# A change to a kernel

A Trainium2 kernel in raw Bass. Each change is traced through the code before it is run; then its result is given, and at the end why.

## The inputs

From the reference program:

~~~python
kernel_name = 'mk_xattn_ffn_d1_seqx_r8_09ea27'
~~~

The reference program's inputs, by name, type and shape:

~~~text
x: float32 [16, 64, 256]
ctx_2048: float32 [16, 64, 256]
L0_xattn_w: float32 [256]
L0_xattn_u: float32 [256]
L0_ffn_gate_w: float32 [256, 32]
L0_ffn_w_gate: float32 [32, 256, 96]
L0_ffn_w_up: float32 [32, 256, 96]
L0_ffn_w_down: float32 [32, 96, 256]
~~~

## The kernel

This version passes the check below. Parts that the changes do not touch are left out, as marked.

~~~python
from contextlib import ExitStack
import concourse.bass as bass
from concourse import mybir
F32 = mybir.dt.float32
F32R = mybir.dt.float32r
BF16 = mybir.dt.bfloat16
ALU = mybir.AluOpType
ACT = mybir.ActivationFunctionType
AX = mybir.AxisListType
P = 128
TOP = 8
EPS = 1e-5
LIMIT = 60.0
class Chain:
    def __init__(self, engine, sem):
        self.engine, self.sem, self.count, self.turn = engine, sem, 0, None
    def add(self, instruction):
        self.count += 1
        instruction.then_inc(self.sem, 1)
        return self.count if self.turn is None else self.turn * self.per_turn + self.count
    def wait(self, value):
        self.engine.wait_ge(self.sem, value)
    def link(self, instruction):
        self.wait(self.add(instruction))
# ... lines 25 to 28 left out
        self.count += (turns - 1) * self.per_turn
        self.turn = None
class Unit:
    def __init__(self, n, tile, tiles, slot, norms, capped):
        self.n, self.tile, self.tiles, self.slot = n, tile, tiles, slot
        self.first_norm, self.second_norm = norms or (None, None)
        self.capped = capped
    def norm_slot(self, norm):
        return 3 if self.slot == 2 and norm is self.second_norm else self.slot
def program(nc, x, ctx_in, decay, bonus, gate_w, w_gate, w_up, w_down, out):
    NB, S, C = x.shape
    E, _, INTER = w_gate.shape
    T = NB * S
    TILES = T // P
    HALF = T // 2
    HT = TILES // 2
    KT = C // P
    BPT = P // S
    NT = 2
    CAP = 2 * (T * TOP // E)
    FT = E * INTER // P
    EG = 4
    GT = EG * INTER // P
    GF = EG * INTER
    QI = P // EG
    GROUPS = E // EG
    assert GT * P == GF and GT * QI == INTER and CAP >= HALF and KT == 2 and GROUPS % 2 == 0
    PART = KT * GF
# ... lines 57 to 63 left out
    with ExitStack() as stack:
        def sb(name, shape, dt=F32):
            return stack.enter_context(nc.sbuf_tensor(name, shape, dt))
        def sem(name):
            return stack.enter_context(nc.semaphore(name))
        ident = sb("ident", [P, P])
        ident_bf = sb("ident_bf", [P, P], BF16)
        ones_bf = sb("ones_bf", [P, P], BF16)
        earlier = sb("earlier", [P, P], BF16)
# ... lines 73 to 77 left out
        decay_sb = sb("decay_sb", [P, KT])
# ... lines 79 to 83 left out
        factors = [sb(f"factors{i}", [P, n * BPT * KT, S]) for i, n in enumerate((NT, 1))]
# ... lines 85 to 94 left out
        counts = sb("counts", [P, E])
        def sets(name, shape, dt=F32):
            return [sb(f"{name}{i}", shape(n), dt) for i, n in enumerate((NT, NT, 1))]
        def norm_sets(name, shape):
            return [sb(f"{name}{i}", shape(n)) for i, n in enumerate((NT, NT, 1, 1))]
        PAIRS = BPT * KT
# ... lines 101 to 105 left out
        state = sets("state", lambda n: [P, 2, n * PAIRS, S])
        inv = sets("inv", lambda n: [P, n * PAIRS, S])
        mixed = sets("mixed", lambda n: [P, KT * n * P])
        def route_sets(name, shape, dt=F32):
            return [sb(f"{name}{i}", shape(n), dt) for i, n in enumerate((HT, 1))]
        replaced = route_sets("replaced", lambda n: [P, n, E])
        first_rest = sb("first_rest", [P, HT, E])
        rank = sb("rank", [P, 1, E])
        top, neg_max = route_sets("top", lambda n: [P, n, TOP]), route_sets("neg_max", lambda n: [P, n])
        top_sum = route_sets("top_sum", lambda n: [P, 2, n])
        mask = route_sets("mask", lambda n: [P, n, E], BF16)
        parts = route_sets("parts", lambda n: [P, n, 3 * E], BF16)
        tile_hi = sb("tile_hi", [P, KT, P], F32R)
        tile_lo = sb("tile_lo", [P, KT, P], F32R)
        raw = [sb(f"raw{i}", [P, 3, PART]) for i in range(2)]
# ... lines 121 to 128 left out
        bank = [stack.enter_context(nc.psum_tensor(f"bank{i}", [P, 512], F32)) for i in range(8)]
# ... lines 130 to 136 left out
        mixed_ps = k_ps
        v_ps = [bank[1], bank[3], bank[5][:, 256:512]]
        h_ps = [bank[1], bank[3], bank[7]]
        logits_ps = [bank[4][:, 0:HT * E], bank[7][:, 256:256 + E]]
        ranks_ps = [bank[7][:, 0:(HT + 1) * E], bank[7][:, 288:288 + 2 * E]]
        parts_ps = [bank[4][:, 256:512].bitcast(BF16), bank[7][:, 384:384 + P // 2].bitcast(BF16)]
        def pairs(ps, n):
            return ps[:, 0:n * PAIRS * S].rearrange("p (b s) -> p b s", s=S)
        den_ps = [pairs(ps, n) for ps, n in zip(k_ps, (NT, NT, 1))]
        num_ps = [pairs(ps, n) for ps, n in zip(v_ps, (NT, NT, 1))]
        wts = [ps.rearrange("p (n e) -> p n e", e=E) for ps in logits_ps]
        rest = [first_rest, bank[7][:, 448:448 + E].rearrange("p (n e) -> p n e", e=E)]
        out_ps = (bank[5], bank[7])
        x_landed = [sem(f"x_landed{i}") for i in range(3)]
        ctx_landed, tile_landed = [sem(f"ctx_landed{i}") for i in range(2)], sem("tile_landed")
# ... lines 152 to 154 left out
        pool_chain, dve_chain, act_chain = sem("pool_chain"), sem("dve_chain"), sem("act_chain")
        consts_ready, settled, tables_ready = sem("consts_ready"), sem("settled"), sem("tables_ready")
        zeroed, shift_ready, factors_ready = sem("zeroed"), sem("shift_ready"), sem("factors_ready")
# ... lines 158 to 161 left out
        weights_ready, keys_ready, den_ready, inv_ready = sem("weights_ready"), sem("keys_ready"), sem("den_ready"), sem("inv_ready")
        mixed_ready, mixed_turned = sem("mixed_ready"), sem("mixed_turned")
        h_normed, h_turned, h_hi_ready, h_lo_ready = sem("h_normed"), sem("h_turned"), sem("h_hi_ready"), sem("h_lo_ready")
        logits_ready, max_ready, expd_ready = sem("logits_ready"), sem("max_ready"), sem("expd_ready")
        mask_ready, ranks_ready, parts_ready, parts_turned, route_ready = sem("mask_ready"), sem("ranks_ready"), sem("parts_ready"), sem("parts_turned"), sem("route_ready")
        h_lo_kept = sem("h_lo_kept")
        w_hi_ready, w_lo_ready = sem("w_hi_ready"), sem("w_lo_ready")
        w_turned, g_ready, u_ready, down_done = sem("w_turned"), sem("g_ready"), sem("u_ready"), sem("down_done")
        s_ready, t1_ready, t_ready, t_hi_ready, t_lo_ready = sem("s_ready"), sem("t1_ready"), sem("t_ready"), sem("t_hi_ready"), sem("t_lo_ready")
        y_copied = [sem(f"y_copied{k}") for k in range(KT)]
        y_turned, out_ready = sem("y_turned"), sem("out_ready")
        first_units = [Unit(n, NT * n, NT, n, (n, n + 3), False) for n in range(2)]
        LATER = HT
        def later(n):
            return Unit(n, n + 2, 1, 2, (n * 2, n * 2 + 1), True)
        early = Unit(2, HT, 1, 2, (2, 5), True)
        first_routed = Unit(0, 0, HT, 0, None, False)
        early_routed = Unit(1, HT, 1, 1, None, True)
        def later_routed(n):
            return Unit(n - 1, n + 2, 1, 1, None, True)
        ROUTED = 1 + LATER
        TURNS = GROUPS // 2
        STEPS = GROUPS * GT
        TURN_STEPS = 2 * GT
# ... lines 186 to 284 left out
            def turn(half, it, front, back, final=False):
                for k in range(TURN_STEPS):
                    if not final or k < TURN_STEPS - 1:
                        product_low(it * TURN_STEPS + (half * STEPS + k), k)
                    if back and k == 0:
                        power(back, back.second_norm)
                    if front and k == 0:
                        power(front, front.first_norm)
                    ahead = k // GT + 1
                    if ahead == 1 or not final:
                        split_low(ahead % 2, k % GT, it * 2 + (half * GROUPS + ahead))
                    if back and k == 2:
                        keep_low(back)
# ... lines 298 to 307 left out
        def _(act):
# ... lines 309 to 313 left out
            act.sem_inc(t_hi_ready, 1)
            act.sem_inc(silu_fetched, 1)
            chain = Chain(act, act_chain)
            def decay_factors():
                act.wait_ge(small_landed, 32)
                act.wait_ge(zeroed, 1)
                for n, table in zip((NT, 1), factors):
                    for k in range(KT):
                        rows = table[:, k * n * BPT:(k + 1) * n * BPT, 1:]
                        nc.scalar.activation(rows, rows, ACT.Exp, bias=decay_sb[:, k:k + 1]).then_inc(factors_ready, 1)
                act.wait_ge(shift_ready, 1)
                nc.scalar.activation(gain[:], near[:], ACT.Exp).then_inc(factors_ready, 1)
            def exps(u):
                act.wait_ge(k_turned if u.slot < 2 else v_turned, u.n + 1)
                per = u.tiles * BPT
                for to in (keys[u.slot], den_ps[u.slot]):
                    for k in range(KT):
                        rows = slice(k * per, (k + 1) * per)
                        last = nc.scalar.activation(to[:, rows, :], den_ps[u.slot][:, rows, :], ACT.Exp, bias=shift[:, k:k + 1])
                    if to is keys[u.slot]:
                        last.then_inc(weights_ready, 1)
                last.then_inc(keys_ready, 1)
            def norm_apply(u, src, ready, norm):
                act.wait_ge(rstd_ready, norm + 1)
                row = u.norm_slot(norm)
                for t in range(u.tiles):
                    tile = u.tile + t
                    last = nc.scalar.activation(normed[row][:, t, :], src[:, bass.ds(tile, 1), :] if u.slot == 2 else src[:, tile, :],
                                                ACT.Identity, bias=offset[row][:, t:t + 1], scale=rstd[row][:, t:t + 1])
                last.then_inc(ready, 1)
            def norm_x(u):
                act.wait_ge(x_landed[u.slot], 32 if u.slot == 0 else 16)
                norm_apply(u, x_sb, k_normed, u.first_norm)
            def norm_h(u):
                norm_apply(u, x1, h_normed, u.second_norm)
            def invert():
                for u in first_units:
                    act.wait_ge(den_ready, u.n + 1)
                    chain.link(nc.scalar.activation(inv[u.slot][:], den_ps[u.slot], ACT.Ln))
                    nc.scalar.activation(inv[u.slot][:], inv[u.slot][:], ACT.Exp, scale=-1.0).then_inc(inv_ready, 1)
            def spread_experts():
                act.wait_ge(consts_ready, 2)
                nc.scalar.activation(spread[:], expert3[:, :, None].to_broadcast([3 * E, E, QI]), ACT.Copy).then_inc(tables_ready, 1)
# ... lines 357 to 367 left out
            def route_exps(u):
                act.wait_ge(max_ready, u.n + 1)
                for t in range(u.tiles):
                    at = wts[u.slot][:, t, :]
                    last = nc.scalar.activation(at, at, ACT.Exp, bias=neg_max[u.slot][:, t:t + 1])
                last.then_inc(expd_ready, 1)
            def take_route(u):
                act.wait_ge(parts_turned, u.n + 1)
                cols = u.tiles * P
                fr = parts_ps[u.slot][0:3 * E, 0:cols]
                nc.scalar.activation(route[:, bass.ds(u.tile * P, cols)], fr, ACT.Copy).then_inc(route_ready, 1)
# ... lines 379 to 381 left out
            def split_high(slot, part, group):
                act.wait_ge(raw_landed[slot], group * 40 + (80 - slot * 40))
                if not isinstance(group, int) or group >= 2:
                    act.wait_ge(down_done, (group - 1) * GT + 2)
                nc.scalar.activation(split_view(whi, slot, part), raw_parts(slot, part), ACT.Copy).then_inc(w_hi_ready, 1)
            nc.scalar.preload_act_table_set("natural_log_exp_and_others")
            decay_factors()
            for u in first_units:
                norm_x(u)
            for u in first_units:
                exps(u)
            norm_x(early)
            act.wait_ge(gate_landed, 16)
            nc.scalar.activation(gate_hi[:], gate_sb[:], ACT.Copy).then_inc(gate_hi_ready, 1)
            for part in range(3):
                split_high(0, part, 0)
            exps(early)
            invert()
            spread_experts()
            for u in first_units:
                norm_h(u)
            for u in first_units:
                take_h(u)
            route_exps(first_routed)
            def step(n, k, between=None):
                act.wait_ge(g_ready, n + 1)
                act.wait_ge(t1_ready, n + 1)
                nc.scalar.activation(s_sb[:], g_ps(k)[:], ACT.Silu).then_inc(s_ready, 1)
                if between:
                    between()
                act.wait_ge(t_ready, n + 2)
                act.wait_ge(down_done, n + 1)
                nc.scalar.activation(t_hi[k % 2][:], t_sb[:], ACT.Copy).then_inc(t_hi_ready, 1)
            def turn(half, it, front, back, routed, before=None, first_turn=False, final=False):
                def first_step():
                    if first_turn:
                        take_route(first_routed)
                    elif before:
                        take_route(before)
                def norms():
                    norm_h(back)
                    if front:
                        norm_x(front)
                def all_exps():
                    if front:
                        exps(front)
                    route_exps(routed)
                    fetch_silu(it * 2)
                beside = {0: first_step, 1: norms, 2: lambda: take_h(back), 3: all_exps}
                if not front:
                    beside[5] = lambda: take_route(routed)
                if half == 0 and not first_turn:
                    fetch_silu(it * 2 - 1)
                for k in range(TURN_STEPS):
                    step(it * TURN_STEPS + (half * STEPS + k), k, beside.get(k) if half == 0 else None)
                    ahead = k // GT + 1
                    if ahead == 1 or not final:
                        split_high(ahead % 2, k % GT, it * 2 + (half * GROUPS + ahead))
# ... lines 440 to 456 left out
        def _(pe):
# ... lines 458 to 477 left out
            def turn_mixed(u):
                pe.wait_ge(mixed_ready, u.n + 1)
                for t in range(u.tiles):
                    for k in range(KT):
                        at = (t * KT + k) * P
                        last = nc.tensor.transpose(mixed_ps[u.slot][:, at:at + P],
                                                   mixed[u.slot][:, (k * u.tiles + t) * P:(k * u.tiles + t + 1) * P], ident[:])
                last.then_inc(mixed_turned, 1)
            def turn_h(u):
                pe.wait_ge(h_normed, u.n + 1)
                if u.slot == 2:
                    pe.wait_ge(route_ready, u.n - 1)
                for t in range(u.tiles):
                    rows = normed[u.norm_slot(u.second_norm)][:, t, :].rearrange("p (c k) -> p k c", k=KT)
                    for k in range(KT):
                        at = (k * u.tiles + t) * P
                        last = nc.tensor.transpose(h_ps[u.slot][:, at:at + P], rows[:, k, :], ident[:])
                last.then_inc(h_turned, 1)
            def logits(u):
                if u is first_routed:
                    pe.wait_ge(gate_ready, 1)
                for t in range(u.tiles):
                    if t % NT == 0:
                        pe.wait_ge(h_hi_ready, u.n + (t // NT + 1 if u is first_routed else 2))
                        pe.wait_ge(h_lo_ready, u.n + (t // NT + 1 if u is first_routed else 2))
                    if u is first_routed:
                        cols = slice((u.tile + t) * P, (u.tile + t + 1) * P)
                        hi, lo = h_hi[:, :, cols], h_lo[:, :, cols]
                    else:
                        hi, lo = tile_hi[:], tile_lo[:]
                    terms = [(a, b, k) for k in range(KT) for a, b in ((hi, gate_hi), (hi, gate_lo), (lo, gate_hi))]
                    for n, (a, b, k) in enumerate(terms):
                        last = nc.tensor.matmul(logits_ps[u.slot][:, t * E:(t + 1) * E], a[:, k, :], b[:, k, :],
                                                start=(n == 0), stop=(n == len(terms) - 1))
                last.then_inc(logits_ready, 1)
            def ranks(u):
                pe.wait_ge(mask_ready, u.n + 1)
                if u is first_routed:
                    pe.wait_ge(consts_ready, 2)
                to = ranks_ps[u.slot]
                if u.capped:
                    for t in range(u.tiles):
                        for s in range(t + 1):
                            nc.tensor.matmul(to[:, t * E:(t + 1) * E], (earlier if s == t else ones_bf)[:], mask[u.slot][:, s, :],
                                             start=(s == 0), stop=(s == t))
                for s in range(u.tiles):
                    last = nc.tensor.matmul(to[:, u.tiles * E:(u.tiles + 1) * E], ones_bf[:], mask[u.slot][:, s, :],
                                            start=(s == 0), stop=(s == u.tiles - 1))
                last.then_inc(ranks_ready, 1)
            def turn_parts(u):
                pe.wait_ge(parts_ready, u.n + 1)
                to = parts_ps[u.slot]
                for t in range(u.tiles):
                    last = nc.tensor.transpose(to[0:3 * E, t * P:(t + 1) * P], parts[u.slot][:, t, :], ident_bf[:])
                last.then_inc(parts_turned, 1)
            def project(n, half, part, slot, j, group):
                tokens = slice(half * HALF, (half + 1) * HALF)
                ps, ready = ((g_ps(j), g_ready), (u_ps(j), u_ready))[part]
                if part == 0 and (not isinstance(n, int) or n >= 2):
                    pe.wait_ge(t_ready, n)
                elif part == 1 and (not isinstance(n, int) or n >= 1):
                    pe.wait_ge(s_ready, n)
                if j == 0:
                    pe.wait_ge(w_hi_ready, group * 3 + (part + 1))
                    pe.wait_ge(w_lo_ready, group * 3 + (part + 1))
                terms = [(w, h, k) for k in range(KT) for w, h in ((whi, h_hi), (whi, h_lo), (wlo, h_hi))]
                for i, (w, h, k) in enumerate(terms):
                    last = nc.tensor.matmul(ps[:], up_weight(w, slot, part, k, j), h[:, k, tokens],
                                            start=(i == 0), stop=(i == len(terms) - 1))
                last.then_inc(ready, 1)
            def weights(n, half, group):
                pe.wait_ge(t1_ready, n + 1)
                nc.tensor.matmul(w_ps[:], spread[:].rearrange("p e i -> p (e i)")[:, bass.ds(group * P, P)],
                                 route[:, half * HALF:(half + 1) * HALF], start=True, stop=True).then_inc(w_turned, 1)
# ... lines 552 to 564 left out
            def keep_clock(count):
                for i in range(count):
                    nc.tensor.matmul(bank[7][:], zeros_bf[:, 0:P], zeros_bf[:], start=(i == 0), stop=(i == count - 1))
# ... lines 568 to 581 left out
            def turn(half, it, front, back, routed, first_turn=False, last_turn=False):
                for k in range(TURN_STEPS):
                    n = it * TURN_STEPS + (half * STEPS + k)
                    slot, j = k // GT, k % GT
                    if half or not first_turn or k:
                        project(n, half, 1, slot, j, it * 2 + (half * GROUPS + slot))
                    if first_turn and k == 0:
                        pe.wait_ge(route_ready, ROUTED if half else 1)
                        if half == 0:
                            pe.wait_ge(tables_ready, 1)
                    if j == 0:
                        weights(n, half, it * 2 + slot)
                    if half == 0 and first_turn and k == 0:
                        keep_clock(5)
                    elif k < TURN_STEPS - 1 or not last_turn:
                        project(n + 1, half, 0, (k + 1) // GT % 2, (k + 1) % GT,
                                it * 2 + (half * GROUPS + (k + 1) // GT))
# ... lines 599 to 627 left out
            keep_clock(7)
            turn_mixed(first_units[0])
            turn_mixed(first_units[1])
            keep_clock(18)
            turn_h(first_units[0])
            turn_h(first_units[1])
            keep_clock(5)
            logits(first_routed)
            project(0, 0, 0, 0, 0, 0)
            project(0, 0, 1, 0, 0, 0)
            project(1, 0, 0, 0, 1, 0)
            ranks(first_routed)
            turn_parts(first_routed)
            turn_mixed(early)
            turn(0, 0, later(3), early, early_routed, first_turn=True)
            with pe.Fori(1, TURNS - 1) as it:
# ... lines 644 to 653 left out
        def _(dve):
# ... lines 655 to 658 left out
            for table in factors:
                last = nc.vector.memset(table[:], 0.0)
            last.then_inc(zeroed, 1)
            nc.vector.memset(counts[:], 0.0)
            link(nc.vector.memset(table_in[:], 0.0))
            def settle():
                dve.sem_inc(settled, 1)
            def link_settled(instruction):
                chain.link(instruction)
                settle()
# ... lines 669 to 681 left out
            def stats_x(u):
                dve.wait_ge(x_landed[u.slot], 32 if u.slot == 0 else 16)
                norm_stats(x_sb, u)
# ... lines 685 to 689 left out
            def flat(a):
                return a.rearrange("p b s -> p (b s)")
            def by_row(a):
                return a[:].rearrange("p (b s) -> p b s", s=S)
            def sums(u):
                s = u.slot
                by_decay = factors[0 if s < 2 else 1][:]
                q, p = den_ps[s], num_ps[s]
                dve.wait_ge(v_turned, u.n + 1)
                link(nc.vector.tensor_scalar(by_row(mixed[s])[:, :, 0:1], p[:, :, 0:1], -1.0 if s < 2 else 1.0, None, ALU.mult))
                dve.wait_ge(weights_ready, u.n + 1)
                weighed = chain.add(nc.vector.tensor_tensor(p, keys[s][:], p, ALU.mult))
                dve.wait_ge(keys_ready, u.n + 1)
                dve.wait_ge(factors_ready, 2 * KT + 1)
                q_done = chain.add(nc.vector.tensor_tensor_scan(flat(state[s][:, 1]), flat(by_decay), flat(q), 0.0, ALU.mult, ALU.add))
                chain.wait(weighed)
                p_done = chain.add(nc.vector.tensor_tensor_scan(flat(state[s][:, 0]), flat(by_decay), flat(p), 0.0, ALU.mult, ALU.add))
                return q_done, p_done
            def fractions(u, q_done, p_done):
                s, per = u.slot, u.tiles * BPT
                for now, before, done in ((den_ps[s], state[s][:, 1], q_done), (num_ps[s], state[s][:, 0], p_done)):
                    chain.wait(done)
                    for k in range(KT):
                        rows = slice(k * per, (k + 1) * per)
                        last = nc.vector.scalar_tensor_tensor(out=now[:, rows, 1:], in0=now[:, rows, 1:], scalar=gain[:, k:k + 1],
                                                              in1=before[:, rows, 0:S - 1], op0=ALU.mult, op1=ALU.add)
                    if done is q_done and s < 2:
                        last.then_inc(den_ready, 1)
                    else:
                        latest = chain.add(last)
                return latest
            def invert(u, done):
                chain.wait(done)
                link(nc.vector.reciprocal(inv[u.slot][:], den_ps[u.slot]))
            def recur(u):
                return fractions(u, *sums(u))
# ... lines 726 to 730 left out
            def mix(u):
                s = u.slot
                inverse = inv[s][:]
                if s < 2:
                    dve.wait_ge(inv_ready, u.n + 1)
                    link(nc.vector.tensor_tensor(den_ps[s], den_ps[s], inverse, ALU.mult))
                    link(nc.vector.scalar_tensor_tensor(out=inverse, in0=den_ps[s], scalar=2.0, in1=inverse,
                                                        op0=ALU.subtract, op1=ALU.mult))
                nc.vector.tensor_tensor(by_row(mixed[s])[:, :, 1:], num_ps[s][:, :, 1:], inverse[:, :, 1:],
                                        ALU.mult).then_inc(mixed_ready, 1)
            def add_mixed(*units):
                for u in units:
                    dve.wait_ge(mixed_turned, u.n + 1)
                    for t in range(u.tiles):
                        y = mixed_ps[u.slot][:, t * C:(t + 1) * C].rearrange("p (k c) -> p c k", k=KT)
                        last = nc.vector.tensor_tensor(x1[:, u.tile + t, :].rearrange("p (c k) -> p c k", k=KT),
                                                       x_sb[:, u.tile + t, :].rearrange("p (c k) -> p c k", k=KT), y,
                                                       ALU.subtract if u.slot < 2 else ALU.add)
                link_settled(last)
                norm_stats(x1, *units)
            def h_low(u):
                dve.wait_ge(h_hi_ready, u.n + 1)
                cols = slice(u.tile * P, (u.tile + u.tiles) * P) if u.slot < 2 else None
                fr = h_ps[u.slot][:, 0:KT * u.tiles * P].rearrange("p (k t) -> p k t", k=KT)
                hi, lo = (h_hi[:, :, cols], h_lo[:, :, cols]) if u.slot < 2 else (tile_hi[:], tile_lo[:])
                nc.vector.tensor_tensor(lo, fr, hi.bitcast(F32), ALU.subtract).then_inc(h_lo_ready, 1)
            def largest(u):
                dve.wait_ge(logits_ready, u.n + 1)
                n = slice(0, u.tiles)
                nc.vector.tensor_reduce(neg_max[u.slot][:, n], wts[u.slot], AX.X, ALU.max, negate=True).then_inc(max_ready, 1)
            def choose(u):
                dve.wait_ge(expd_ready, u.n + 1)
                settle()
                n = slice(0, u.tiles)
                for t in range(u.tiles):
                    last = nc.vector.max(top[u.slot][:, t, :], wts[u.slot][:, t, :])
                link_settled(last)
                for t in range(u.tiles):
                    nc.vector.match_replace(out=replaced[u.slot][:, t, :], in_to_replace=top[u.slot][:, t, :],
                                            in_values=wts[u.slot][:, t, :], imm_value=-1.0)
                link(nc.vector.reduce_sum(top_sum[u.slot][:, 0, n], top[u.slot][:, n, :], AX.X))
                nc.vector.reciprocal(top_sum[u.slot][:, 1, n], top_sum[u.slot][:, 0, n])
                link(nc.vector.tensor_scalar(mask[u.slot][:, n, :], replaced[u.slot][:, n, :], 0.0, None, ALU.is_lt))
                for t in range(u.tiles):
                    last = nc.vector.scalar_tensor_tensor(out=wts[u.slot][:, t, :], in0=wts[u.slot][:, t, :],
                                                          scalar=top_sum[u.slot][:, 1, t:t + 1], in1=mask[u.slot][:, t, :],
                                                          op0=ALU.mult, op1=ALU.mult)
                last.then_inc(mask_ready, 1)
                dve.wait_ge(mask_ready, u.n + 1)
            def weigh(u):
                s, n = u.slot, slice(0, u.tiles)
                def count():
                    dve.wait_ge(ranks_ready, u.n + 1)
                    link(nc.vector.tensor_tensor(counts[:], counts[:], ranks_ps[s][:, u.tiles * E:(u.tiles + 1) * E], ALU.add))
                if u.capped:
                    dve.wait_ge(ranks_ready, u.n + 1)
                    for t in range(u.tiles):
                        last = nc.vector.tensor_tensor(rank[:, t, :], ranks_ps[s][:, t * E:(t + 1) * E], counts[:], ALU.add)
                    link(last)
                    link(nc.vector.scalar_tensor_tensor(out=wts[s][:, n, :], in0=rank[:, n, :], scalar=float(CAP),
                                                        in1=wts[s][:, n, :], op0=ALU.is_lt, op1=ALU.mult))
                    count()
                part = [parts[s][:, n, i * E:(i + 1) * E] for i in range(3)]
                first = chain.add(nc.vector.tensor_copy(part[0], wts[s][:, n, :]))
                if not u.capped:
                    count()
                chain.wait(first)
                link(nc.vector.tensor_tensor(rest[s][:, n, :], wts[s][:, n, :], part[0], ALU.subtract))
                link(nc.vector.tensor_copy(part[1], rest[s][:, n, :]))
                nc.vector.tensor_tensor(part[2], rest[s][:, n, :], part[1], ALU.subtract).then_inc(parts_ready, 1)
            for u in first_units:
                stats_x(u)
            bonus_parts()
            stats_x(early)
            recur(first_units[0])
            recur(first_units[1])
            for u in first_units:
                mix(u)
            add_mixed(*first_units)
            in_hand = recur(early)
            dve.wait_ge(gate_hi_ready, 1)
            nc.vector.tensor_tensor(gate_lo[:], gate_sb[:], gate_hi[:].bitcast(F32), ALU.subtract).then_inc(gate_ready, 1)
            invert(early, in_hand)
            for u in first_units:
                h_low(u)
            mix(early)
            largest(first_routed)
            choose(first_routed)
            weigh(first_routed)
            def step(n, k, group):
                dve.wait_ge(w_turned, group + 1)
                dve.wait_ge(s_ready, n + 1)
                dve.wait_ge(t_ready, n + 1)
                nc.vector.tensor_tensor(t1_sb[:], w_ps[:], s_sb[:], ALU.mult).then_inc(t1_ready, 1)
                dve.wait_ge(t1_ready, n + 2)
                dve.wait_ge(u_ready, n + 1)
                dve.wait_ge(t_hi_ready, n + 1)
                dve.wait_ge(t_lo_ready, n + 1)
                nc.vector.tensor_tensor(t_sb[:], u_ps(k)[:], t1_sb[:], ALU.mult).then_inc(t_ready, 1)
            def turn(half, it, front, back, routed):
                beside = {0: [(add_mixed, back), (stats_x, front)], 2: [(h_low, back), (largest, routed)],
                          3: [(choose, routed), (begin_sums, front)], 4: [(end_sums, front)],
                          5: [(mix, front), (weigh, routed)]}
                if not front:
                    beside[4] = [(weigh, routed)]
                    del beside[5]
                for k in range(TURN_STEPS):
                    step(it * TURN_STEPS + (half * STEPS + k), k, it * 2 + (half * GROUPS + k // GT))
                    for stage, u in beside.get(k, []):
                        if u:
                            stage(u)
            LINKS = 21
# ... lines 843 to 874 left out
_INS = ['x', 'ctx_2048', 'L0_xattn_w', 'L0_xattn_u', 'L0_ffn_gate_w', 'L0_ffn_w_gate', 'L0_ffn_w_up', 'L0_ffn_w_down']
_OUTS = [((16, 64, 256), 'float32')]
def kernel(**inputs):
# ... lines 878 to 883 left out
    for name in _INS:
        a = _np.ascontiguousarray(inputs[name])
        arrays[f"in_{name}_dram"] = a
        args.append(nc.dram_tensor(f"in_{name}_dram", a.shape, _mybir.dt.from_np(a.dtype), kind="ExternalInput").ap())
    for i, (shape, dtype) in enumerate(_OUTS):
        dt = _mybir.dt.from_np(_np.dtype(dtype))
        args.append(nc.dram_tensor(f"out_{i}_dram", shape, dt, kind="ExternalOutput").ap())
# ... lines 891 to 895 left out
~~~

## The check

Each version is built for the chip and then run in the instruction-level simulator with its race detector on. The run must end, and the outputs must be finite and agree with the reference within bounds. A version can fail by a data race, a semaphore race, a deadlock, NaN or inf, wrong values, a read of memory that it has not written, or a refusal by the build. The simulator fills memory that was never written with NaN and refuses most reads of bytes that still belong to an earlier tile. The race detector takes semaphore waits and drains, with what follows from them, as order. Queue order serves between TensorE's matmuls and transposes, except in the row-tile case below; on another engine it does not order a compute instruction's write after an earlier compute instruction's read, whatever the distance. It also counts as data races, when nothing orders them, two engines on one PSUM bank and 32-partition quadrant, reads included; two matmuls from different row tiles of one tiling mode into one bank and quadrant; and two Pool instructions in which different Q7 cores both read or both write the same 16 partitions, the cores being counted from each operand's start partition. A wait on an engine's compute instruction covers its earlier compute instructions. Most reads of SBUF or PSUM bytes last written under another tensor's name are refused, padding included.

## Change 1, to the kernel above

~~~diff
--- before.py
+++ after.py
@@ -29,10 +29,11 @@
         self.count += (turns - 1) * self.per_turn
         self.turn = None
 class Unit:
-    def __init__(self, n, tile, tiles, slot, norms, capped):
+    def __init__(self, n, tile, tiles, slot, norms, capped, by_log=False):
         self.n, self.tile, self.tiles, self.slot = n, tile, tiles, slot
         self.first_norm, self.second_norm = norms or (None, None)
         self.capped = capped
+        self.by_log = by_log
     def norm_slot(self, norm):
         return 3 if self.slot == 2 and norm is self.second_norm else self.slot
 def program(nc, x, ctx_in, decay, bonus, gate_w, w_gate, w_up, w_down, out):
@@ -106,15 +107,13 @@
         state = sets("state", lambda n: [P, 2, n * PAIRS, S])
         inv = sets("inv", lambda n: [P, n * PAIRS, S])
         mixed = sets("mixed", lambda n: [P, KT * n * P])
-        def route_sets(name, shape, dt=F32):
-            return [sb(f"{name}{i}", shape(n), dt) for i, n in enumerate((HT, 1))]
-        replaced = route_sets("replaced", lambda n: [P, n, E])
-        first_rest = sb("first_rest", [P, HT, E])
+        replaced = sets("replaced", lambda n: [P, n, E])
+        first_rest = [sb(f"first_rest{i}", [P, NT, E]) for i in range(2)]
         rank = sb("rank", [P, 1, E])
-        top, neg_max = route_sets("top", lambda n: [P, n, TOP]), route_sets("neg_max", lambda n: [P, n])
-        top_sum = route_sets("top_sum", lambda n: [P, 2, n])
-        mask = route_sets("mask", lambda n: [P, n, E], BF16)
-        parts = route_sets("parts", lambda n: [P, n, 3 * E], BF16)
+        top, neg_max = sets("top", lambda n: [P, n, TOP]), sets("neg_max", lambda n: [P, n])
+        top_sum = sets("top_sum", lambda n: [P, 2, n])
+        mask = sets("mask", lambda n: [P, n, E], BF16)
+        parts = sets("parts", lambda n: [P, n, 3 * E], BF16)
         tile_hi = sb("tile_hi", [P, KT, P], F32R)
         tile_lo = sb("tile_lo", [P, KT, P], F32R)
         raw = [sb(f"raw{i}", [P, 3, PART]) for i in range(2)]
@@ -137,15 +136,17 @@
         mixed_ps = k_ps
         v_ps = [bank[1], bank[3], bank[5][:, 256:512]]
         h_ps = [bank[1], bank[3], bank[7]]
-        logits_ps = [bank[4][:, 0:HT * E], bank[7][:, 256:256 + E]]
-        ranks_ps = [bank[7][:, 0:(HT + 1) * E], bank[7][:, 288:288 + 2 * E]]
-        parts_ps = [bank[4][:, 256:512].bitcast(BF16), bank[7][:, 384:384 + P // 2].bitcast(BF16)]
+        logits_ps = [bank[0][:, 0:NT * E], bank[4][:, 0:NT * E], bank[7][:, 256:256 + E]]
+        first_counts_ps = bank[7][:, 0:E]
+        ranks_ps = bank[7][:, 288:288 + 2 * E]
+        parts_ps = [*(bank[i][:, 256:256 + NT * P // 2].bitcast(BF16) for i in (0, 4)),
+                    bank[7][:, 384:384 + P // 2].bitcast(BF16)]
         def pairs(ps, n):
             return ps[:, 0:n * PAIRS * S].rearrange("p (b s) -> p b s", s=S)
         den_ps = [pairs(ps, n) for ps, n in zip(k_ps, (NT, NT, 1))]
         num_ps = [pairs(ps, n) for ps, n in zip(v_ps, (NT, NT, 1))]
         wts = [ps.rearrange("p (n e) -> p n e", e=E) for ps in logits_ps]
-        rest = [first_rest, bank[7][:, 448:448 + E].rearrange("p (n e) -> p n e", e=E)]
+        rest = [*first_rest, bank[7][:, 448:448 + E].rearrange("p (n e) -> p n e", e=E)]
         out_ps = (bank[5], bank[7])
         x_landed = [sem(f"x_landed{i}") for i in range(3)]
         ctx_landed, tile_landed = [sem(f"ctx_landed{i}") for i in range(2)], sem("tile_landed")
@@ -164,22 +165,22 @@
         h_normed, h_turned, h_hi_ready, h_lo_ready = sem("h_normed"), sem("h_turned"), sem("h_hi_ready"), sem("h_lo_ready")
         logits_ready, max_ready, expd_ready = sem("logits_ready"), sem("max_ready"), sem("expd_ready")
         mask_ready, ranks_ready, parts_ready, parts_turned, route_ready = sem("mask_ready"), sem("ranks_ready"), sem("parts_ready"), sem("parts_turned"), sem("route_ready")
-        h_lo_kept = sem("h_lo_kept")
+        h_lo_kept, counted = sem("h_lo_kept"), sem("counted")
         w_hi_ready, w_lo_ready = sem("w_hi_ready"), sem("w_lo_ready")
         w_turned, g_ready, u_ready, down_done = sem("w_turned"), sem("g_ready"), sem("u_ready"), sem("down_done")
         s_ready, t1_ready, t_ready, t_hi_ready, t_lo_ready = sem("s_ready"), sem("t1_ready"), sem("t_ready"), sem("t_hi_ready"), sem("t_lo_ready")
         y_copied = [sem(f"y_copied{k}") for k in range(KT)]
         y_turned, out_ready = sem("y_turned"), sem("out_ready")
-        first_units = [Unit(n, NT * n, NT, n, (n, n + 3), False) for n in range(2)]
+        first_units = [Unit(n, NT * n, NT, n, (n, n + 3), False, by_log=True) for n in range(2)]
         LATER = HT
         def later(n):
             return Unit(n, n + 2, 1, 2, (n * 2, n * 2 + 1), True)
-        early = Unit(2, HT, 1, 2, (2, 5), True)
-        first_routed = Unit(0, 0, HT, 0, None, False)
-        early_routed = Unit(1, HT, 1, 1, None, True)
+        early = Unit(2, HT, 1, 2, (2, 5), True, by_log=True)
+        first_routed = [Unit(n, NT * n, NT, n, None, False) for n in range(2)]
+        early_routed = Unit(2, HT, 1, 2, None, True)
         def later_routed(n):
-            return Unit(n - 1, n + 2, 1, 1, None, True)
-        ROUTED = 1 + LATER
+            return Unit(n, n + 2, 1, 2, None, True)
+        ROUTED = 2 + LATER
         TURNS = GROUPS // 2
         STEPS = GROUPS * GT
         TURN_STEPS = 2 * GT
@@ -314,13 +315,13 @@
             act.sem_inc(t_hi_ready, 1)
             act.sem_inc(silu_fetched, 1)
             chain = Chain(act, act_chain)
-            def decay_factors():
+            def decay_factors(n, table):
                 act.wait_ge(small_landed, 32)
                 act.wait_ge(zeroed, 1)
-                for n, table in zip((NT, 1), factors):
-                    for k in range(KT):
-                        rows = table[:, k * n * BPT:(k + 1) * n * BPT, 1:]
-                        nc.scalar.activation(rows, rows, ACT.Exp, bias=decay_sb[:, k:k + 1]).then_inc(factors_ready, 1)
+                for k in range(KT):
+                    rows = table[:, k * n * BPT:(k + 1) * n * BPT, 1:]
+                    nc.scalar.activation(rows, rows, ACT.Exp, bias=decay_sb[:, k:k + 1]).then_inc(factors_ready, 1)
+            def bonus_gain():
                 act.wait_ge(shift_ready, 1)
                 nc.scalar.activation(gain[:], near[:], ACT.Exp).then_inc(factors_ready, 1)
             def exps(u):
@@ -346,11 +347,10 @@
                 norm_apply(u, x_sb, k_normed, u.first_norm)
             def norm_h(u):
                 norm_apply(u, x1, h_normed, u.second_norm)
-            def invert():
-                for u in first_units:
-                    act.wait_ge(den_ready, u.n + 1)
-                    chain.link(nc.scalar.activation(inv[u.slot][:], den_ps[u.slot], ACT.Ln))
-                    nc.scalar.activation(inv[u.slot][:], inv[u.slot][:], ACT.Exp, scale=-1.0).then_inc(inv_ready, 1)
+            def invert(u):
+                act.wait_ge(den_ready, u.n + 1)
+                chain.link(nc.scalar.activation(inv[u.slot][:], den_ps[u.slot], ACT.Ln))
+                nc.scalar.activation(inv[u.slot][:], inv[u.slot][:], ACT.Exp, scale=-1.0).then_inc(inv_ready, 1)
             def spread_experts():
                 act.wait_ge(consts_ready, 2)
                 nc.scalar.activation(spread[:], expert3[:, :, None].to_broadcast([3 * E, E, QI]), ACT.Copy).then_inc(tables_ready, 1)
@@ -385,24 +385,30 @@
                     act.wait_ge(down_done, (group - 1) * GT + 2)
                 nc.scalar.activation(split_view(whi, slot, part), raw_parts(slot, part), ACT.Copy).then_inc(w_hi_ready, 1)
             nc.scalar.preload_act_table_set("natural_log_exp_and_others")
-            decay_factors()
-            for u in first_units:
-                norm_x(u)
-            for u in first_units:
-                exps(u)
+            norm_x(first_units[0])
+            decay_factors(NT, factors[0])
+            bonus_gain()
+            exps(first_units[0])
+            norm_x(first_units[1])
+            exps(first_units[1])
             norm_x(early)
+            decay_factors(1, factors[1])
             act.wait_ge(gate_landed, 16)
             nc.scalar.activation(gate_hi[:], gate_sb[:], ACT.Copy).then_inc(gate_hi_ready, 1)
-            for part in range(3):
+            invert(first_units[0])
+            exps(early)
+            for part in range(2):
                 split_high(0, part, 0)
-            exps(early)
-            invert()
+            invert(first_units[1])
+            split_high(0, 2, 0)
             spread_experts()
             for u in first_units:
                 norm_h(u)
             for u in first_units:
                 take_h(u)
-            route_exps(first_routed)
+            invert(early)
+            for u in first_routed:
+                route_exps(u)
             def step(n, k, between=None):
                 act.wait_ge(g_ready, n + 1)
                 act.wait_ge(t1_ready, n + 1)
@@ -415,7 +421,8 @@
             def turn(half, it, front, back, routed, before=None, first_turn=False, final=False):
                 def first_step():
                     if first_turn:
-                        take_route(first_routed)
+                        for u in first_routed:
+                            take_route(u)
                     elif before:
                         take_route(before)
                 def norms():
@@ -486,7 +493,9 @@
             def turn_h(u):
                 pe.wait_ge(h_normed, u.n + 1)
                 if u.slot == 2:
-                    pe.wait_ge(route_ready, u.n - 1)
+                    pe.wait_ge(route_ready, u.n)
+                    if u is early:
+                        pe.wait_ge(counted, 1)
                 for t in range(u.tiles):
                     rows = normed[u.norm_slot(u.second_norm)][:, t, :].rearrange("p (c k) -> p k c", k=KT)
                     for k in range(KT):
@@ -494,13 +503,12 @@
                         last = nc.tensor.transpose(h_ps[u.slot][:, at:at + P], rows[:, k, :], ident[:])
                 last.then_inc(h_turned, 1)
             def logits(u):
-                if u is first_routed:
+                if u is first_routed[0]:
                     pe.wait_ge(gate_ready, 1)
+                pe.wait_ge(h_hi_ready, u.n + 1)
+                pe.wait_ge(h_lo_ready, u.n + 1)
                 for t in range(u.tiles):
-                    if t % NT == 0:
-                        pe.wait_ge(h_hi_ready, u.n + (t // NT + 1 if u is first_routed else 2))
-                        pe.wait_ge(h_lo_ready, u.n + (t // NT + 1 if u is first_routed else 2))
-                    if u is first_routed:
+                    if u.slot < 2:
                         cols = slice((u.tile + t) * P, (u.tile + t + 1) * P)
                         hi, lo = h_hi[:, :, cols], h_lo[:, :, cols]
                     else:
@@ -510,20 +518,17 @@
                         last = nc.tensor.matmul(logits_ps[u.slot][:, t * E:(t + 1) * E], a[:, k, :], b[:, k, :],
                                                 start=(n == 0), stop=(n == len(terms) - 1))
                 last.then_inc(logits_ready, 1)
+            def first_counts():
+                pe.wait_ge(mask_ready, 2)
+                pe.wait_ge(consts_ready, 2)
+                chosen = [mask[slot][:, t, :] for slot in range(2) for t in range(NT)]
+                for n, m in enumerate(chosen):
+                    last = nc.tensor.matmul(first_counts_ps, ones_bf[:], m, start=(n == 0), stop=(n == len(chosen) - 1))
+                last.then_inc(ranks_ready, 1)
             def ranks(u):
                 pe.wait_ge(mask_ready, u.n + 1)
-                if u is first_routed:
-                    pe.wait_ge(consts_ready, 2)
-                to = ranks_ps[u.slot]
-                if u.capped:
-                    for t in range(u.tiles):
-                        for s in range(t + 1):
-                            nc.tensor.matmul(to[:, t * E:(t + 1) * E], (earlier if s == t else ones_bf)[:], mask[u.slot][:, s, :],
-                                             start=(s == 0), stop=(s == t))
-                for s in range(u.tiles):
-                    last = nc.tensor.matmul(to[:, u.tiles * E:(u.tiles + 1) * E], ones_bf[:], mask[u.slot][:, s, :],
-                                            start=(s == 0), stop=(s == u.tiles - 1))
-                last.then_inc(ranks_ready, 1)
+                nc.tensor.matmul(ranks_ps[:, 0:E], earlier[:], mask[u.slot][:, 0, :], start=True, stop=True)
+                nc.tensor.matmul(ranks_ps[:, E:2 * E], ones_bf[:], mask[u.slot][:, 0, :], start=True, stop=True).then_inc(ranks_ready, 1)
             def turn_parts(u):
                 pe.wait_ge(parts_ready, u.n + 1)
                 to = parts_ps[u.slot]
@@ -586,13 +591,13 @@
                     if half or not first_turn or k:
                         project(n, half, 1, slot, j, it * 2 + (half * GROUPS + slot))
                     if first_turn and k == 0:
-                        pe.wait_ge(route_ready, ROUTED if half else 1)
+                        pe.wait_ge(route_ready, ROUTED if half else 2)
                         if half == 0:
                             pe.wait_ge(tables_ready, 1)
                     if j == 0:
                         weights(n, half, it * 2 + slot)
                     if half == 0 and first_turn and k == 0:
-                        keep_clock(5)
+                        pass
                     elif k < TURN_STEPS - 1 or not last_turn:
                         project(n + 1, half, 0, (k + 1) // GT % 2, (k + 1) % GT,
                                 it * 2 + (half * GROUPS + (k + 1) // GT))
@@ -628,16 +633,17 @@
             keep_clock(7)
             turn_mixed(first_units[0])
             turn_mixed(first_units[1])
-            keep_clock(18)
+            keep_clock(12)
             turn_h(first_units[0])
             turn_h(first_units[1])
-            keep_clock(5)
-            logits(first_routed)
+            logits(first_routed[0])
+            logits(first_routed[1])
             project(0, 0, 0, 0, 0, 0)
             project(0, 0, 1, 0, 0, 0)
             project(1, 0, 0, 0, 1, 0)
-            ranks(first_routed)
-            turn_parts(first_routed)
+            for u in first_routed:
+                turn_parts(u)
+            first_counts()
             turn_mixed(early)
             turn(0, 0, later(3), early, early_routed, first_turn=True)
             with pe.Fori(1, TURNS - 1) as it:
@@ -659,7 +665,6 @@
             for table in factors:
                 last = nc.vector.memset(table[:], 0.0)
             last.then_inc(zeroed, 1)
-            nc.vector.memset(counts[:], 0.0)
             link(nc.vector.memset(table_in[:], 0.0))
             def settle():
                 dve.sem_inc(settled, 1)
@@ -696,24 +701,25 @@
                 by_decay = factors[0 if s < 2 else 1][:]
                 q, p = den_ps[s], num_ps[s]
                 dve.wait_ge(v_turned, u.n + 1)
-                link(nc.vector.tensor_scalar(by_row(mixed[s])[:, :, 0:1], p[:, :, 0:1], -1.0 if s < 2 else 1.0, None, ALU.mult))
+                link(nc.vector.tensor_scalar(by_row(mixed[s])[:, :, 0:1], p[:, :, 0:1], -1.0 if u.by_log else 1.0, None, ALU.mult))
                 dve.wait_ge(weights_ready, u.n + 1)
                 weighed = chain.add(nc.vector.tensor_tensor(p, keys[s][:], p, ALU.mult))
                 dve.wait_ge(keys_ready, u.n + 1)
-                dve.wait_ge(factors_ready, 2 * KT + 1)
+                dve.wait_ge(factors_ready, KT if s < 2 else 2 * KT + 1)
                 q_done = chain.add(nc.vector.tensor_tensor_scan(flat(state[s][:, 1]), flat(by_decay), flat(q), 0.0, ALU.mult, ALU.add))
                 chain.wait(weighed)
                 p_done = chain.add(nc.vector.tensor_tensor_scan(flat(state[s][:, 0]), flat(by_decay), flat(p), 0.0, ALU.mult, ALU.add))
                 return q_done, p_done
             def fractions(u, q_done, p_done):
                 s, per = u.slot, u.tiles * BPT
+                dve.wait_ge(factors_ready, KT + 1)
                 for now, before, done in ((den_ps[s], state[s][:, 1], q_done), (num_ps[s], state[s][:, 0], p_done)):
                     chain.wait(done)
                     for k in range(KT):
                         rows = slice(k * per, (k + 1) * per)
                         last = nc.vector.scalar_tensor_tensor(out=now[:, rows, 1:], in0=now[:, rows, 1:], scalar=gain[:, k:k + 1],
                                                               in1=before[:, rows, 0:S - 1], op0=ALU.mult, op1=ALU.add)
-                    if done is q_done and s < 2:
+                    if done is q_done and u.by_log:
                         last.then_inc(den_ready, 1)
                     else:
                         latest = chain.add(last)
@@ -731,7 +737,7 @@
             def mix(u):
                 s = u.slot
                 inverse = inv[s][:]
-                if s < 2:
+                if u.by_log:
                     dve.wait_ge(inv_ready, u.n + 1)
                     link(nc.vector.tensor_tensor(den_ps[s], den_ps[s], inverse, ALU.mult))
                     link(nc.vector.scalar_tensor_tensor(out=inverse, in0=den_ps[s], scalar=2.0, in1=inverse,
@@ -745,7 +751,7 @@
                         y = mixed_ps[u.slot][:, t * C:(t + 1) * C].rearrange("p (k c) -> p c k", k=KT)
                         last = nc.vector.tensor_tensor(x1[:, u.tile + t, :].rearrange("p (c k) -> p c k", k=KT),
                                                        x_sb[:, u.tile + t, :].rearrange("p (c k) -> p c k", k=KT), y,
-                                                       ALU.subtract if u.slot < 2 else ALU.add)
+                                                       ALU.subtract if u.by_log else ALU.add)
                 link_settled(last)
                 norm_stats(x1, *units)
             def h_low(u):
@@ -779,44 +785,44 @@
                 dve.wait_ge(mask_ready, u.n + 1)
             def weigh(u):
                 s, n = u.slot, slice(0, u.tiles)
-                def count():
-                    dve.wait_ge(ranks_ready, u.n + 1)
-                    link(nc.vector.tensor_tensor(counts[:], counts[:], ranks_ps[s][:, u.tiles * E:(u.tiles + 1) * E], ALU.add))
                 if u.capped:
-                    dve.wait_ge(ranks_ready, u.n + 1)
-                    for t in range(u.tiles):
-                        last = nc.vector.tensor_tensor(rank[:, t, :], ranks_ps[s][:, t * E:(t + 1) * E], counts[:], ALU.add)
-                    link(last)
+                    dve.wait_ge(ranks_ready, u.n)
+                    link(nc.vector.tensor_tensor(rank[:, 0, :], ranks_ps[:, 0:E], counts[:], ALU.add))
                     link(nc.vector.scalar_tensor_tensor(out=wts[s][:, n, :], in0=rank[:, n, :], scalar=float(CAP),
                                                         in1=wts[s][:, n, :], op0=ALU.is_lt, op1=ALU.mult))
-                    count()
+                    link(nc.vector.tensor_tensor(counts[:], counts[:], ranks_ps[:, E:2 * E], ALU.add))
                 part = [parts[s][:, n, i * E:(i + 1) * E] for i in range(3)]
-                first = chain.add(nc.vector.tensor_copy(part[0], wts[s][:, n, :]))
-                if not u.capped:
-                    count()
-                chain.wait(first)
+                link(nc.vector.tensor_copy(part[0], wts[s][:, n, :]))
                 link(nc.vector.tensor_tensor(rest[s][:, n, :], wts[s][:, n, :], part[0], ALU.subtract))
                 link(nc.vector.tensor_copy(part[1], rest[s][:, n, :]))
                 nc.vector.tensor_tensor(part[2], rest[s][:, n, :], part[1], ALU.subtract).then_inc(parts_ready, 1)
+            def count_first():
+                dve.wait_ge(ranks_ready, 1)
+                nc.vector.tensor_copy(counts[:], first_counts_ps).then_inc(counted, 1)
             for u in first_units:
                 stats_x(u)
             bonus_parts()
+            recur(first_units[0])
             stats_x(early)
-            recur(first_units[0])
             recur(first_units[1])
             for u in first_units:
                 mix(u)
-            add_mixed(*first_units)
-            in_hand = recur(early)
+            for u in first_units:
+                add_mixed(u)
+            in_hand = sums(early)
             dve.wait_ge(gate_hi_ready, 1)
             nc.vector.tensor_tensor(gate_lo[:], gate_sb[:], gate_hi[:].bitcast(F32), ALU.subtract).then_inc(gate_ready, 1)
-            invert(early, in_hand)
-            for u in first_units:
-                h_low(u)
+            h_low(first_units[0])
+            fractions(early, *in_hand)
+            h_low(first_units[1])
+            largest(first_routed[0])
+            choose(first_routed[0])
+            largest(first_routed[1])
+            weigh(first_routed[0])
+            choose(first_routed[1])
+            weigh(first_routed[1])
             mix(early)
-            largest(first_routed)
-            choose(first_routed)
-            weigh(first_routed)
+            count_first()
             def step(n, k, group):
                 dve.wait_ge(w_turned, group + 1)
                 dve.wait_ge(s_ready, n + 1)
~~~

### Trace

1. The hunks in order.
   - `Unit` gains `by_log`.
   - `replaced`, `top`, `neg_max`, `top_sum`, `mask` and `parts` go from two slots to three through `sets`; `first_rest` becomes two buffers.
   - PSUM: `logits_ps` moves to banks 0, 4 and 7, `first_counts_ps` is in bank 7, and `parts_ps` is in banks 0, 4 and 7.
   - `counted` is new. Routed units are renumbered 0, 1, 2 and up; `ROUTED = 2 + LATER`; `first_units` and `early` are `by_log`.
   - ACT: `decay_factors` is split, `bonus_gain` is new, `invert` is per unit, the prologue is reordered, and `invert(early)` is new.
   - PE: waits in `turn_h` and `logits`, `first_counts`, a short `ranks`, fewer `keep_clock` matmuls.
   - DVE: the `counts` memset goes; thresholds on `factors_ready` change; `sums`, `fractions`, `mix` and `add_mixed` test `by_log`; `weigh` is shortened; `count_first` is new; the prologue is reordered.

2. Space. The split arrays keep four first tiles plus one later tile in total, so SBUF barely changes. The three-slot `sets` allocate sizes 2, 2 and 1, matching `Unit.tiles` for slots 0, 1 and 2.

3. Are the renumbered counts consistent? T = 16·64 = 1024, so TILES = 8, HT = 4, LATER = 4. First routed units n = 0, 1 bring `mask_ready`, `parts_ready`, `parts_turned`, `route_ready`, `max_ready` and `expd_ready` to 2; `early_routed` (n = 2) brings them to 3. `later_routed(n)` is n with tile n+2, so a middle unit 3 has tile 5 and the last, 5, has tile 7. `ranks_ready` is 1 after `first_counts` and 2 after the early unit; `weigh` waits for `u.n` = 2. `turn_h(early)` waits for `route_ready` 2, and `later(3)` for 3, the early route. ROUTED = 6 is the total of routes. The counts agree.

4. `factors_ready`: ACT adds 2 (first table), 1 (`gain`), 2 (second table). `sums` waits for 2 with slots 0 and 1 and 5 with slot 2; `fractions` waits for KT + 1 = 3 before reading `gain`. Every threshold names the increments it needs, since one engine makes them in order.

5. Does the new prologue deadlock? ACT: `invert(first_units[0])` needs `den_ready` 1 from `recur(first_units[0])`, which needs factors 3 and keys 1, both earlier on ACT. DVE `recur(first_units[1])` needs keys 2, also earlier. `mix(first_units[1])` needs `inv_ready` 2, after `exps(early)` on ACT. ACT `invert(early)` needs `den_ready` 3, from `fractions(early, ...)`, which stands behind `h_low(first_units[0])`, needing `h_hi_ready` 1 from a `take_h` before `invert(early)`. Then max 1, exp 1, max 2, exp 2 alternate in both queues. PE's `first_counts` needs masks 2, and DVE's `count_first` follows with `ranks_ready` 1. No cycle shows in the printed lines.

6. Is `counts` read before it is written? The memset is gone, but `count_first` writes all [P, E]. The first reader is `weigh(early_routed)` in the first turn, after `link_settled` in `add_mixed`, a chain wait on a later DVE instruction, which covers the copy. Bank 7 is protected from `turn_h(early)` by `pe.wait_ge(counted, 1)`, and the removed `keep_clock(5)` no longer writes there.

7. Chain counts in the loop: `weigh` had six links when capped (rank, product, count, copy, rest, part) and has six now. `fractions` for later units has `by_log` False, so both halves still go to the chain. `LINKS = 21` is not disturbed.

8. Sign: with `by_log`, `mix` forms (d·inv − 2)·inv, a negative reciprocal; column 0 is multiplied by −1.0; `add_mixed` subtracts. For `early` all three tests now say True, so values are consistent.

9. Bank 0 for `logits_ps[0]`: `logits(first_routed[0])` waits for `h_lo_ready` 1, a DVE instruction after both `add_mixed` calls, so an earlier use of bank 0 as `mixed_ps[0]` would be over. `parts_ps[0]` is written after `parts_ready` 1, past every read of `wts[0]`. The definitions of `g_ps`, `u_ps`, `w_ps` and `k_ps` are left out, so whether a project touches bank 0 is not settled here.

10. Which banks does `early` use when ACT inverts it? `v_ps[2]` is `bank[5][:, 256:512]`, so `num_ps[2]` is in bank 5. `den_ps[2]` comes from `k_ps[2]`, whose line is left out. Printed evidence: `v_ps[2]` begins at column 256, leaving exactly the 256 columns (PAIRS·S = 4·64) that `k_ps[2]` needs. Also, `exps` waits for `k_turned if u.slot < 2 else v_turned`: slot 2 must wait for the value transposes before its keys are read, as one shared bank requires. Slots 0 and 1, whose values sit in banks 1 and 3, need only `k_turned`. The inference is that den and num of slot 2 share bank 5.

11. Does the passing code contradict that, since `sums(early)` touches `num_ps[2]` near ACT's `exps(early)`? Before the change ACT ran `exps(early)` and then `invert()`, and DVE passed `inv_ready` 2 in `mix` before `recur(early)`; the exps were finished. The changed order keeps this: `invert(first_units[1])` follows `exps(early)`. In the turn, `begin_sums` follows `choose`, whose `expd_ready` wait follows ACT's `exps(front)`. Each printed use is compatible with a shared bank.

12. Now the new access. In `fractions`, den goes first: `if done is q_done and u.by_log: last.then_inc(den_ready, 1)`. DVE then goes on to two `scalar_tensor_tensor` instructions that read and write `num_ps[2]`. ACT has `act.wait_ge(den_ready, u.n + 1)`, value 3, then `nc.scalar.activation(inv[u.slot][:], den_ps[u.slot], ACT.Ln)`, a read of `den_ps[2]`. Is anything else ordering that Ln behind the num half? Before it ACT has `norm_h` twice and `take_h` twice; their producers are norm statistics and h transposes, all from earlier DVE work, GpSimd or PE. `h_low(first_units[1])` comes after the fractions, but ACT does not need it before `invert(early)`. The p half only calls `chain.add`, a semaphore whose wait is on DVE. No printed wait carries num completion to ACT before the Ln.

13. For slots 0 and 1 this overlap was harmless: the num banks are 1 and 3, with den apart. The old `early` path used `invert(early, in_hand)` on DVE after both halves, so no second engine was involved. The Trainium skill's PSUM page says two engines in one bank and 32-partition quadrant collide even at disjoint columns, reads included. Both accesses cover all 128 partitions. The check counts this as a data race.

14. Weighing. Counts, signs, the `counts` lifetime and progress close. The unordered ACT Ln on `den_ps[2]` beside DVE's num half in bank 5 does not close; it rests on the inferred place of `k_ps[2]`, well supported by `v_turned` and the column split. It lies in the prologue, before any output, and the missing order holds on every run. The forecast is a PSUM bank conflict reported as a data race.

Verdict before the run: it fails with a data race (chance of passing: 10 in 100).

### Result

The version failed with a data race.

~~~text
PsumBankConflict: PSUM bank conflict (core 0): Activation READ(bank5) and the earlier DVE WRITE(bank5) both use PSUM bank 5, partitions 0-31, and nothing orders them: the earlier instruction is DVE instruction #70 and engine Activation is only synchronized with DVE instructions through #68.
Prior Instruction I-2517 : DVE TensorScalarPtr out=[dt.float32@bank5_set+385:[[512, 128], [64, 2], [1, 63]]] in=[dt.float32@bank5_set+385:[[512, 128], [64, 2], [1, 63]], dt.float32@gain_set+1:[[2, 128], [1, 1]], dt.float32@state2_set+128:[[512, 128], [64, 2], [1, 63]]] op0=AluOpType.mult reverse0=False op1=AluOpType.add reverse1=False apply_transpose=False is_tensor_scalar_addr=False is_scalar_tensor_tensor=True is_tensor_tensor_scan=False negate_second_output=False  update:S[dve_chain]++1
Current Instruction I-673 : ACT Activation wait:S[den_ready]>=3 out=[dt.float32@inv2_set:[[256, 128], [1, 256]]] in=[dt.float32@bank5_set:[[512, 128], [1, 256]], 0, 1, 0] func=ActivationFunctionType.Ln  update:S[act_chain]++1
~~~

## Trying a fix

Step 12 found it: DVE #68 is the den half's last instruction, carrying `den_ready` 3; #70, writing bank 5 from column 385, is the num half's second. ACT's Ln reads `bank5_set`. The repair signals slot 2 after its num half.

~~~diff
--- before.py
+++ after.py
@@ -720,5 +720,5 @@
                         last = nc.vector.scalar_tensor_tensor(out=now[:, rows, 1:], in0=now[:, rows, 1:], scalar=gain[:, k:k + 1],
                                                               in1=before[:, rows, 0:S - 1], op0=ALU.mult, op1=ALU.add)
-                    if done is q_done and u.by_log:
+                    if u.by_log and done is (q_done if s < 2 else p_done):
                         last.then_inc(den_ready, 1)
                     else:
~~~

For `early`, `den_ready` 3 now comes from the num half's second instruction, so the Ln follows both halves. The den half takes the chain increment instead, so the chain total and a defined `latest` remain. `mix(early)` is ordered behind num through `inv_ready`. Slots 0 and 1 and later units are unchanged. No new cycle appears. The remaining risk is a hidden second fault: left-out users of `settled`, or projects in bank 0 or 4. Chance of passing: 85 in 100.

The patched version passed the check.

The run confirms the cause and the cure: for `early`, `den_ready` 3 now rises after the num half, so the `Ln` starts behind both. It gives up only the overlap of that `Ln` with the num half; the rest of the change stays. The run reports no second fault, though the forecast feared one in the users of `settled` or in banks 0 and 4. The patched version was not run on a chip. Later units have `by_log` False, so both their halves go to the DVE chain and `mix` waits for no `inv_ready`; no other printed place needs mending. The body of `end_sums` is left out.

## Why change 1 failed

The rule that decides the case is the check's: two engines on one PSUM bank and 32-partition quadrant need an order, reads included, whatever the columns. Before the change `s < 2` kept `early` off `den_ready`, and DVE took its inverse after both halves. On a chip the PSUM page of the Trainium skill reports `PSUM_COLLISION` for such overlaps and mostly wrong data for the colliding reads.

The trace in hindsight. Step 12 decided it, and step 10's inferred place of `k_ps[2]`, whose line is left out, is settled by the message: a read of 256 columns from the start of `bank5_set`. Step 12 also rested on the unseen `take_h`; the message confirms the missing order. Step 9 left bank 0 open, and in the patched version the simulator found no conflict there. PAIRS·S = 4·64 = 256, the six links in `weigh` and ROUTED = 6 hold on a recount.

To carry over. When an instruction on a PSUM tensor moves to another engine, check that each access by the other engines to the same bank and 32-partition quadrant is ordered before it or after it, not only the accesses to the tensor being read.
